# A change to a kernel

A Trainium2 kernel in raw Bass. Each change is traced through the code before it is run; then its result is given, and at the end why.

## The inputs

The reference program's inputs, by name, type and shape:

~~~text
x: float32 [3125, 32]
src: int32 [100000]
dst: int32 [100000]
edge_attr_4: float32 [100000, 4]
edge_weight: float32 [100000]
L2_gnn_conv_w: float32 [3, 8, 32, 32]
L2_gnn_conv_b: float32 [3, 8, 32]
L2_gnn_wc: float32 [3, 3, 32]
L2_gnn_bg: float32 [3, 4, 32]
L3_gnn_W1: float32 [64, 64]
L3_gnn_b1: float32 [64]
L3_gnn_W2: float32 [64, 128]
L3_gnn_b2: float32 [128]
L3_gnn_W3: float32 [128, 64]
L3_gnn_b3: float32 [64]
L3_gnn_W4: float32 [64, 32]
L3_gnn_b4: float32 [32]
~~~

## The kernel

This version passes the check below. Parts that the changes do not touch are left out, as marked.

~~~python
from contextlib import ExitStack, contextmanager
import concourse.bass as bass
from concourse import mybir
F32, I32, U32, BF16 = mybir.dt.float32, mybir.dt.int32, mybir.dt.uint32, mybir.dt.bfloat16
I16, U8 = mybir.dt.int16, mybir.dt.uint8
ALU, ACT, AX = mybir.AluOpType, mybir.ActivationFunctionType, mybir.AxisListType
N, E, D = 3125, 100000, 32
P = 128
HI = -(-N // P)
NPAD = HI * P
RUN = -(-(N + E) // P)
DMA_TILES, HOT_TILES = 21, 16
CT = DMA_TILES + HOT_TILES
SETS = (DMA_TILES, DMA_TILES, DMA_TILES - HOT_TILES)
CHUNKS = -(-(RUN + 1) // CT)
COLS = CHUNKS * CT
HOT = HOT_TILES * P
BANK = 512
HOT_BANKS = HOT // BANK
RING, ACT_RING = 8, 3
# ... lines 21 to 26 stand in the diff
ID_BITS = 17
ID_MASK = (1 << ID_BITS) - 1
KEY_BIAS = 64
# ... lines 30 to 33 left out
DST_BLOCKS = 5
DST_GROUPS = HI // DST_BLOCKS
DST_NODES = DST_BLOCKS * P
BUCKETS = DST_GROUPS * HI
FILLS = BUCKETS + 3 * DST_GROUPS
TILE, QUADS, STEPS1 = BANK, 4, 58
SUBS = TILE // P
TILES = QUADS * STEPS1
SLOTS = TILES * TILE
PER = SLOTS // P
SUBTILES, STEP_SUBS = TILES * SUBS, QUADS * SUBS
CHUNK = QUADS * TILE
FILLER = BUCKETS * P + KEY_BIAS
TABLE_BLOCKS = HI
BLOCK_BITS, BLOCK_BYTES = 5, 4 * D * 2
GROUP_BIT = SUBS * BLOCK_BITS
assert HI % DST_BLOCKS == 0 and E + BUCKETS * (P - 1) + DST_GROUPS * (TILE - P) <= SLOTS
assert EF + FILLS <= SORT and FILLER < 16256
def expected_step(i):
    first, last = (b * (E // BUCKETS + P // 2) // TILE for b in (i, i + 1))
# ... lines 54 to 69 left out
def program(nc, x, src, dst, edge_weight, conv_w, conv_b, wc, bg, W1, b1, W2, b2, W3, b3, W4, b4, out):
# ... lines 71 to 90 left out
    hot_index_dram = nc.dram_tensor("hot_index_dram", [len(SETS), CHUNKS * HOT_TILES, P], I16, kind="Internal").ap()
# ... lines 92 to 105 left out
    def chain(engine, sem):
        count = [0]
        def link(instruction):
            count[0] += 1
            instruction.then_inc(sem, 1)
            engine.wait_ge(sem, count[0])
        return link
    with ctx:
        def sb(name, shape, dt=F32, stack=ctx):
            return stack.enter_context(nc.sbuf_tensor(name, shape, dt))
        dst_col = sb("dst_col", [P, SUBTILES])
        w_col = sb("w_col", [P, SUBTILES])
# ... lines 118 to 120 left out
        end_row = [None, sb("end_row1", [P, HI], U32)]
        fix_row = [None, sb("fix_row1", [P, 1], U32)]
        whole = [None, sb("whole1", [D, P])]
        best_row = sb("best_row", [P, BUCKETS], U32)
        bucket_steps = sb("bucket_steps", [1, BUCKETS], I32)
# ... lines 126 to 131 stand in the diff
        ends = sb("ends", [P, HI, D])
        spare = sb("spare", [P, HI, D])
        parts = sb("parts", [P, TABLE_BLOCKS, 4, D], BF16)
        stat = sb("stat", [P, 4, HI])
        node_f = sb("node_f", [P, HI])
        minus_node = sb("minus_node", [P, HI])
        identity = sb("identity", [P, P])
        sum_parts = sb("sum_parts", [SPLIT, D], BF16)
        minus_parts = sb("minus_parts", [SPLIT, D], BF16)
        def split_rows(link, of, cols=slice(0, HI)):
            left, of = spare[:, cols, :], of[:, cols, :]
# ... lines 143 to 147 left out
        with ExitStack() as own:
# ... lines 149 to 154 left out
            with phase("loaded", "iota_done", "padded", "vec", "keyed", "x_cleared", "stored") as (
# ... lines 156 to 170 left out
                def _(pool):
# ... lines 172 to 174 left out
                    pool.affine_select(out=identity[:, :], in_=identity[:, :], compare_op=ALU.not_equal, fill=1.0,
                                       base=0, pattern=[[-1, P]], channel_multiplier=1).then_inc(padded, 1)
# ... lines 177 to 240 left out
        with ExitStack() as own:
# ... lines 242 to 245 left out
            turned = own.enter_context(nc.psum_tensor("turned", [P, SORT], F32))
            load_t = own.enter_context(nc.psum_tensor("load_t", [P, SORT], F32))
# ... lines 248 to 276 left out
            def sort_tensor(pe, turn_ready, turned_done, copied, swapped=None, load_turned=None, load_moved=None):
                for n in range(turns):
                    pe.wait_ge(turn_ready, n + 1)
                    if n:
                        pe.wait_ge(copied, n)
                    turn_blocks(turned, ping[0]).then_inc(turned_done, 1)
                    if swapped:
                        pe.wait_ge(swapped, STAGES_BEFORE[n])
                        if n:
                            pe.wait_ge(load_moved, n)
                        turn_blocks(load_t, load[STAGES_BEFORE[n] % 2]).then_inc(load_turned, 1)
# ... lines 288 to 369 left out
            key_rows = sb("key_rows", [STEPS1, QUADS, TILE], I32, own)
            weight_rows = sb("weight_rows", [STEPS1, QUADS, TILE], F32, own)
# ... lines 372 to 384 left out
            count0 = sb("count0", [P, BUCKETS], F32, own)
            fill = sb("fill", [P, BUCKETS], F32, own)
            fill_int = sb("fill_int", [P, BUCKETS], I32, own)
            filled = sb("filled", [P, BUCKETS], F32, own)
            base = sb("base", [P, BUCKETS + 1], F32, own)
# ... lines 390 to 406 left out
            tmp = sb("tmp", [P, COLS], F32, own)
            hot_cols = sb("hot_cols", [P, 1, HOTS], F32, own)
            hot_rows = sb("hot_rows", [P, 1, len(HOT_PARTS), P], I16, own)
            ends_in = [sb(f"ends_in{o}", [P, EF], I32, own) for o in range(2)]
            low = sb("low", [P, EF], I32, own)
            high = sb("high", [P, EF], I32, own)
            low16 = sb("low16", [P, EF], BF16, own)
            high16 = sb("high16", [P, EF], BF16, own)
            EB = 20
# ... lines 416 to 435 stand in the diff
            hist = own.enter_context(nc.psum_tensor("hist", [P, BANK], F32))
            sums = own.enter_context(nc.psum_tensor("sums", [P, BANK], F32))
            full_t = own.enter_context(nc.psum_tensor("full_t", [P, BANK], F32))
            out_of_order = [of[:, :].bitcast(I32) for of in (hist, full_t)]
            hot_t = [own.enter_context(nc.psum_tensor(f"hot_t{i}", [P, BANK], F32)) for i in range(1)]
# ... lines 441 to 459 stand in the diff
                    sp.dma_start(ends_in[1][0:EP, :], dst.rearrange("(p f) -> p f", p=EP)).then_inc(ends_loaded, 16)
                    sp.dma_start(w_in[0:EP, :], edge_weight.rearrange("(p f) -> p f", p=EP)).then_inc(ends_loaded, 16)
# ... lines 462 to 466 left out
                    sp.dma_start(keys_dram[0, :, EF:EF + FILLS], fill_shifted[:, :]).then_inc(fills_out, 16)
# ... lines 468 to 470 left out
                    sp.wait_ge(swapped, len(STAGE_BITS))
# ... lines 472 to 483 left out
                    for q in range(QUADS - 1):
                        at = (q + 1) * STEPS1 * TILE - 1
# ... lines 486 to 505 left out
                def _(pool):
                    pool.iota(ramp[:, :], [[1, P]], base=0, channel_multiplier=0,
                              allow_small_or_imprecise_dtypes=True).then_inc(const_done, 1)
                    pool.iota(node_f[:, :], [[P, HI]], base=0, channel_multiplier=1,
                              allow_small_or_imprecise_dtypes=True).then_inc(const_done, 1)
                    pool.iota(slot_ramp[:, :], [[1, COLS]], base=0, channel_multiplier=0,
                              allow_small_or_imprecise_dtypes=True).then_inc(const_done, 1)
                    pool.iota(part_f[:, :], [[0, 1]], base=0, channel_multiplier=1,
                              allow_small_or_imprecise_dtypes=True).then_inc(const_done, 1)
                    pool.memset(ones[:, :], 1.0).then_inc(const_done, 1)
                    pool.iota(bucket_key[:, :], [[P, BUCKETS]], base=P - 1 + KEY_BIAS - FILLER, channel_multiplier=0,
                              allow_small_or_imprecise_dtypes=True).then_inc(const_done, 1)
                    pool.iota(part_c[:, :], [[P, 3]], base=P, channel_multiplier=1,
                              allow_small_or_imprecise_dtypes=True).then_inc(const_done, 1)
                    pool.wait_ge(const_done, 7)
                    pool.affine_select(out=upto[:, :], in_=ones[:, :], compare_op=ALU.is_ge, fill=0.0,
                                       base=0, pattern=[[1, P]], channel_multiplier=-1).then_inc(const_done, 1)
# ... lines 523 to 564 stand in the diff
                    sort_scalar_loaded(act, turned_done0, copied0, load_ready, swapped, kept, load_turned, load_moved)
                    def move_columns(to, of, moved):
                        for half in range(2):
                            of_half = to.rearrange("p (k h i) -> p h i k", h=2, i=STEP_SUBS // 2)[:, half, :, :]
                            act.activation(of_half, of[:, half * BANK:half * BANK + STEP_SUBS // 2 * STEPS1].rearrange("p (i k) -> p i k", k=STEPS1),
                                           ACT.Copy).then_inc(moved, 1)
                    act.wait_ge(key_rows_turned, 1)
                    move_columns(col_key[:, :].bitcast(F32), turned, key_cols_moved)
                    act.wait_ge(load_cols_turned, 1)
                    move_columns(w_col[:, :], load_t, load_cols_moved)
# ... lines 575 to 582 stand in the diff
                    V = nc.vector
                    V.memset(slot_key[1][:, RUN + 1:COLS], 0)
                    V.memset(before_key[:, :], 0)
                    V.memset(zero_rows[:, :], 0.0).then_inc(cleared, 1)
                    def slots_by_dst():
# ... lines 588 to 602 left out
                        link(V.tensor_scalar(f1[:, :], part_f[:, :], float(COLS), None, ALU.mult))
                        link(V.tensor_tensor(fix_row[1][:, :], f1[:, :], first[:, :], ALU.add))
                        link(V.tensor_copy(tmp[:, D:2 * D], full[:, 0:1].broadcast_to([P, D])))
# ... lines 606 to 629 stand in the diff
                        link(V.tensor_copy(count0[:, :], hist[:, 0:BUCKETS]))
                        V.drain().then_inc(count_ready, 1)
                        dve.wait_ge(sums_done, 1)
# ... lines 633 to 639 left out
                        for of in (fill, filled):
                            last = by_group(of[:, :])[:, :, HI - 1]
# ... lines 642 to 647 left out
                        for c in range(3):
                            at = fill_key[:, BUCKETS + c * DST_GROUPS:BUCKETS + (c + 1) * DST_GROUPS]
# ... lines 650 to 697 left out
                    def slots_by_group():
# ... lines 699 to 734 left out
                        V.drain().then_inc(root_rows_ready, 1)
                    dve.wait_ge(const_done, 8)
# ... lines 737 to 743 left out
                    for g in range(2, DST_GROUPS):
                        link(V.scalar_tensor_tensor(high16[0:EP, :], ends_in[1][0:EP, :], float(g * DST_NODES), high16[0:EP, :], ALU.is_ge, ALU.add))
                    link(V.scalar_tensor_tensor(high16[0:EP, :], high16[0:EP, :], float(HI), high[0:EP, :], ALU.mult, ALU.add))
# ... lines 747 to 795 stand in the diff
        gathered = staged = own_row = value = result = None
        def chunk_buffers(stack, n):
# ... lines 798 to 809 left out
        def layer_norm(dve, link, norm_ready, norm_root, count, to, of):
            V = nc.vector
            mean, var = stat[:, 0, :], stat[:, 1, :]
            link(V.tensor_reduce(mean, of, AX.X, ALU.add))
            link(V.tensor_scalar(mean, mean, 1.0 / D, None, ALU.mult))
            link(V.tensor_tensor(to, of, mean.unsqueeze(2).broadcast_to([P, HI, D]), ALU.subtract))
            link(V.tensor_tensor(spare[:, :, :], to, to, ALU.mult))
            link(V.tensor_reduce(var, spare[:, :, :], AX.X, ALU.add))
            link(V.tensor_scalar(var, var, 1.0 / D, EPS, ALU.mult, ALU.add))
            V.drain().then_inc(norm_ready, 1)
            dve.wait_ge(norm_root, count)
            link(V.reciprocal(stat[:, 3, :], stat[:, 2, :]))
            link(V.tensor_tensor(to, to, stat[:, 3, :].unsqueeze(2).broadcast_to([P, HI, D]), ALU.mult))
# ... lines 823 to 825 left out
        def gather_chunk(pool, o, k, chunk_in, used, share):
            if k >= 2:
                pool.wait_ge(used, k - 1)
            for t in dma_columns(k, share):
                at = k * CT + t
# ... lines 831 to 907 left out
        BEFORE, REST = BANK - P, DST_GROUPS * BANK
        with ExitStack() as own:
# ... lines 910 to 913 left out
            dst_kept = [sb(f"dst_kept{i}", [P, len(KEPT_SUBS), DST_NODES], BF16, own) for i in range(3)]
            def one_hot_of(n):
                c, i = divmod(n, STEP_SUBS)
# ... lines 917 to 939 stand in the diff
                        if k < STEPS1:
                            if k >= 2:
                                sp.wait_ge(source_ready, k - 1)
                            sp.dma_start(index_rows[k % 2][:, :], step_row(step_src_dram, k)).then_inc(src_in[k % 2], 16)
                        if k % 8 == 4 and k // 8 < QUADS:
                            q = k // 8
                            of_quad = slot_inside_dram[q * STEPS1 * TILE:(q + 1) * STEPS1 * TILE]
                            sp.dma_start(joined[q * D:(q + 1) * D, :, :].rearrange("p k s -> p (k s)"), of_quad.partition_broadcast(D)).then_inc(joined_in, 16)
# ... lines 948 to 960 left out
                def _(pe):
# ... lines 962 to 969 left out
                    def sources_of(m):
                        number = numbers[m]
                        return [table[:, bass.ds(((number // (1 << (j * BLOCK_BITS))) % (1 << BLOCK_BITS) * BLOCK_BYTES).with_bounds(
                            min_val=0, max_val=(HI - 1) * BLOCK_BYTES, guaranteed_mod_val=0, out_of_modulus=BLOCK_BYTES), SPLIT * 2)].bitcast(BF16)
# ... lines 974 to 984 stand in the diff
                            h = i * DST_BLOCKS + r if i < DST_GROUPS else (r + 1) * DST_BLOCKS - 1
                            at = BEFORE - r * P
                            nc.tensor.matmul(bank(i), own_rows(h), identity16[:, at:at + BANK], start=(r == 0), stop=False)
# ... lines 988 to 990 left out
                    for k in range(STEPS1 + 1):
                        c = k - 1
                        for q in range(QUADS):
                            m = k * QUADS + q
                            t = m - QUADS
                            if m < TILES:
# ... lines 997 to 1000 left out
                                for j in range(SUBS):
                                    i = q * SUBS + j
                                    last = nc.tensor.matmul(rows_found[:, j * SPLIT:(j + 1) * SPLIT], source[k % 3][:, i * P:(i + 1) * P], sources[j],
                                                            start=True, stop=True)
# ... lines 1005 to 1010 stand in the diff
                                    i = q * SUBS + j
                                    n = c * STEP_SUBS + i
                                    pe.wait_ge(hot_ready, n + 1)
                                    nc.tensor.matmul(to[0], found[c % 2][:, i, :], one_hot_of(n)[:, 0:BANK], start=False, stop=False)
                                    nc.tensor.matmul(to[1], found[c % 2][:, i, :], one_hot_of(n)[:, BANK:DST_NODES], start=False, stop=False).then_inc(added, 1)
# ... lines 1016 to 1025 left out
                                        pe.lower_ap(a)
                    for i in range(DST_GROUPS + 2):
                        nc.tensor.matmul(bank(i), own_rows(0), identity16[:, BANK:2 * BANK], start=False, stop=True).then_inc(closed, 1)
# ... lines 1029 to 1037 stand in the diff
                        k, q = divmod(m, QUADS)
# ... lines 1039 to 1051 stand in the diff
                    link = chain(dve, vec)
                    V = nc.vector
# ... lines 1054 to 1060 stand in the diff
                            dve.wait_ge(src_in[k % 2], 16 * (k // 2 + 1))
                            if k >= 3:
                                dve.wait_ge(made_out[k % 3], 16 * (k // 3))
                                dve.wait_ge(tile_found, (k - 2) * QUADS)
                            V.tensor_scalar(source[k % 3][:, :], index_rows[k % 2][:, :], node_f[:, 0:1], None, ALU.is_equal).then_inc(source_ready, 1)
                        c = k - 1
                        for n in range(c * STEP_SUBS, (c + 1) * STEP_SUBS) if c >= 0 else ():
                            i = n - c * STEP_SUBS
                            if i == KEPT_SUBS[0] and c >= 3:
                                dve.wait_ge(kept_out[c % 3], 16 * (c // 3))
                                dve.wait_ge(added, (c - 2) * STEP_SUBS)
                            r = c * len(MADE_SUBS) + MADE_SUBS.index(i) - HOTS1 if i in MADE_SUBS else -1
                            if r >= 0:
                                c_was, was = divmod(r, len(MADE_SUBS))
                                dve.wait_ge(added, c_was * STEP_SUBS + MADE_SUBS[was] + 1)
# ... lines 1076 to 1085 stand in the diff
            index_rows = [sb(f"dst_rows{i}", [P, 2, CHUNK], I16, own) for i in range(2)]
            source = [sb(f"source{i}", [P, 2, CHUNK], BF16, own) for i in range(2)]
            factor = [sb(f"factor{i}", [P, TILE], F32, own) for i in range(3)]
# ... lines 1089 to 1091 left out
            best = [sb(f"best{i}", [P, TILE], F32, own) for i in range(2)]
            best_out = [sb(f"best_out{i}", [P, TILE], F32, own) for i in range(3)]
# ... lines 1094 to 1099 stand in the diff
            GROUP = HI // GROUPS
            AHEAD = 2
# ... lines 1102 to 1111 left out
            def load_factor(sp, k, factor_in):
                sp.dma_start(factor[k % 3][:, :], step_weight_dram[k].unsqueeze(1).broadcast_to([QUADS, D, TILE])).then_inc(factor_in[k % 3], 16)
# ... lines 1114 to 1117 left out
            with phase("index_in0", "index_in1", "source_in0", "source_in1", "factor_in0", "factor_in1", "hot_ready",
# ... lines 1119 to 1134 left out
                def _(dve):
                    link = chain(dve, vec)
# ... lines 1137 to 1142 stand in the diff
                            make_hot(k, b, hot_ready)
            with nc.Fori(0, 10, hint_back_edge=True):
                with phase("vec", "index_in0", "index_in1", "source_in0", "source_in1", "factor_in0", "factor_in1", "factor_in2",
                           "hot_ready", "tile_done", "tile_moved", "sum_done", "risen_ready", "best_ready", "turned_ready",
# ... lines 1147 to 1152 left out
                    ends_in = (ends_in0, ends_in1, ends_in2, ends_in3, ends_in4)
# ... lines 1154 to 1338 left out
        GW = len(GATES) * D
        with ExitStack() as own:
            BEFORE = BANK - P
# ... lines 1342 to 1378 left out
            rows_found = own.enter_context(nc.psum_tensor("rows_found", [P, BANK], F32))
            REST = DST_GROUPS * BANK
            with nc.Fori(0, 3, hint_back_edge=True) as layer:
                with phase("vec", "weights_in", "bias_ready", "source_in0", "source_in1", "source_in2", "tile_found", "tile_moved", "found_used",
                           "weighed_ready", "part_ready", "message_ready", "hot_ready", "added", "closed", "flat_ready", "gates_done", "act_done", "out_ready", "out_done", "kept_in0", "kept_in1", "kept_in2") as (
                        block, vec, weights_in, bias_ready, source_in0, source_in1, source_in2, tile_found, tile_moved, found_used,
                        weighed_ready, part_ready, message_ready, hot_ready, added, closed, flat_ready, gates_done, act_done, out_ready, out_done, kept_in0, kept_in1, kept_in2):
# ... lines 1386 to 1609 left out
        NS = len(STEPS)
        with ExitStack() as own:
# ... lines 1612 to 1631 left out
            acc = own.enter_context(nc.psum_tensor("acc3", [P, BANK], F32))
            ps0 = own.enter_context(nc.psum_tensor("ps0", [P, BANK], F32))
            ps1 = own.enter_context(nc.psum_tensor("ps1", [P, BANK], F32))
            ps2 = [own.enter_context(nc.psum_tensor(f"ps2_{i}", [P, BANK], F32)) for i in range(2)]
            ps3 = own.enter_context(nc.psum_tensor("ps3", [P, BANK], F32))
            ps4 = [own.enter_context(nc.psum_tensor(f"ps4_{i}", [P, BANK // D, D], F32)) for i in range(2)]
# ... lines 1638 to 1885 left out
~~~

## The check

Each version is built for the chip and then run in the instruction-level simulator with its race detector on. The run must end, and the outputs must be finite and agree with the reference within bounds. A version can fail by a data race, a semaphore race, a deadlock, NaN or inf, wrong values, a read of memory that it has not written, or a refusal by the build. The simulator fills memory that was never written with NaN and refuses most reads of bytes that still belong to an earlier tile.

## Change 1, to the kernel above

~~~diff
--- before.py
+++ after.py
@@ -21,6 +21,7 @@
 ACT_BLOCKS = (8, 16, 24)
 DVE_BLOCKS = tuple(b for b in range(HI) if b not in ACT_BLOCKS)
 SPLIT = 3 * D
+MARKED, OUT = SPLIT + 4, D + 4
 EP, EF = 125, 800
 SORT = 1024
 LOG_F, LOG_N = 10, 17
@@ -126,6 +127,7 @@
         tile_info = sb("tile_info", [1, TILES], I32)
         crossing = sb("crossing", [P, QUADS - 1, HI])
         degree = sb("degree", [P, HI])
+        degree_sums = sb("degree_sums", [P, 2 * HI])
         inv_root = sb("inv_root", [P, HI])
         state = sb("state", [P, HI, D])
         rows = sb("rows", [P, HI, D])
@@ -416,20 +418,12 @@
             one_low = sb("one_low", [P, 2, EB, P], BF16, own)
             one_high = sb("one_high", [P, 2, EB, BUCKETS], BF16, own)
             w_in = sb("w_in_order", [P, EF], F32, own)
-            w_parts = sb("w_parts", [P, 3, EF], BF16, own)
             ramp = sb("ramp", [P, P], F32, own)
             ramp16 = sb("ramp16", [P, P], BF16, own)
             slot_ramp = sb("slot_ramp", [P, COLS], F32, own)
             part_f = sb("part_f", [P, 1], F32, own)
             upto = sb("upto", [P, P], F32, own)
             ones = sb("ones", [P, P], F32, own)
-            count = sb("count", [P, HI], F32, own)
-            total = sb("total", [P, HI], F32, own)
-            cum = sb("cum", [P, HI + 1], F32, own)
-            last_at = sb("last_at", [P, HI], F32, own)
-            t0 = sb("t0", [P, HI], F32, own)
-            t1 = sb("t1", [P, HI], F32, own)
-            run = sb("run", [P, HI], I32, own)
             first = sb("first", [P, 1], F32, own)
             full = sb("full", [P, 1], F32, own)
             f1 = sb("f1", [P, 1], F32, own)
@@ -441,19 +435,16 @@
             with phase("sort_in0", "turn_ready0", "turned_done0", "copied0", "keys_out0", "sort_in1", "turn_ready1", "turned_done1", "copied1", "keys_out1",
                        "keys_in0", "keys_in1", "key_rows_in", "key_rows_turned", "key_cols_moved", "ends_loaded", "const_done", "vec", "cleared", "zeros_out",
                        "hot_ready", "hot_used", "count_ready", "sums_done", "full_ready", "full_turned",
-                       "cols_ready", "cols_turned", "index_ready", "index_out", "root_ready", "root_done",
+                       "cols_ready", "cols_turned", "index_ready", "index_out",
                        "filled_ready", "fills_out", "slots_ready", "slots_out", "load_ready", "swapped", "kept", "load_turned", "load_moved", "loads_out", "load_rows_in",
                        "load_cols_turned", "load_cols_moved", "dst_ready", "positive", "rooted", "root_rows_ready", "rows_out") as (
                     block, sort_in0, turn_ready0, turned_done0, copied0, keys_out0, sort_in1, turn_ready1, turned_done1, copied1, keys_out1,
                     keys_in0, keys_in1, key_rows_in, key_rows_turned, key_cols_moved, ends_loaded, const_done, vec, cleared, zeros_out,
                     hot_ready, hot_used, count_ready, sums_done, full_ready, full_turned,
-                    cols_ready, cols_turned, index_ready, index_out, root_ready, root_done,
+                    cols_ready, cols_turned, index_ready, index_out,
                     filled_ready, fills_out, slots_ready, slots_out, load_ready, swapped, kept, load_turned, load_moved, loads_out, load_rows_in,
                     load_cols_turned, load_cols_moved, dst_ready, positive, rooted, root_rows_ready, rows_out):
                 steps = EF // EB
-                def buckets_of(o, n):
-                    cols = BUCKETS if not o else 4 * HI
-                    return one_high[0:EP, n % 2, :, 0:cols]
                 @block.sync
                 def _(sp):
                     sp.dma_start(ends_in[0][0:EP, :], src.rearrange("(p f) -> p f", p=EP)).then_inc(ends_loaded, 16)
@@ -523,42 +514,33 @@
                 @block.tensor
                 def _(pe):
                     pe.wait_ge(const_done, 8)
-                    for o in range(2):
-                        if o:
-                            pe.wait_ge(full_ready, 1)
-                            nc.tensor.transpose(full_t[0:D, P:2 * P], tmp[:, D:2 * D], identity[:, :]).then_inc(full_turned, 1)
-                        cols = (BUCKETS, HI)[o]
-                        for s in range(steps):
-                            n = o * steps + s
-                            pe.wait_ge(hot_ready, n + 1)
-                            if o and not s:
-                                pe.wait_ge(count_ready, 1)
-                            columns = buckets_of(o, n)
-                            for f in range(EB):
-                                last = nc.tensor.matmul(hist[:, 0:(BUCKETS, 4 * HI)[o]], one_low[0:EP, n % 2, f, :], columns[:, f, :],
-                                                        start=(s == 0 and f == 0), stop=(s == steps - 1 and f == EB - 1))
-                            last.then_inc(hot_used, 1)
-                        pe.wait_ge(count_ready, o + 1)
-                        counts = (count0, count)[o]
-                        nc.tensor.matmul(sums[:, 0:cols], upto[:, :], counts[:, :], start=True, stop=True)
-                        nc.tensor.matmul(sums[:, cols:2 * cols], ones[:, :], counts[:, :], start=True, stop=True).then_inc(sums_done, 1)
-                        if not o:
-                            sort_tensor(pe, turn_ready0, turned_done0, copied0, swapped, load_turned, load_moved)
-                            def turn_rows(to, of):
-                                for i in range(STEP_SUBS):
-                                    half, at = divmod(i, STEP_SUBS // 2)
-                                    q, j = divmod(i, SUBS)
-                                    last = nc.tensor.transpose(to[:, half * BANK + at * STEPS1:half * BANK + (at + 1) * STEPS1],
-                                                               of[:, q, j * P:(j + 1) * P].bitcast(F32), identity[0:STEPS1, 0:STEPS1])
-                                return last
-                            pe.wait_ge(key_rows_in, 16 * QUADS)
-                            pe.wait_ge(copied0, turns)
-                            turn_rows(turned, key_rows).then_inc(key_rows_turned, 1)
-                            pe.wait_ge(load_rows_in, 16 * QUADS)
-                            pe.wait_ge(load_moved, turns)
-                            turn_rows(load_t, weight_rows).then_inc(load_cols_turned, 1)
-                            pe.wait_ge(key_cols_moved, 2)
-                            sort_tensor(pe, turn_ready1, turned_done1, copied1)
+                    for n in range(steps):
+                        pe.wait_ge(hot_ready, n + 1)
+                        for f in range(EB):
+                            last = nc.tensor.matmul(hist[:, 0:BUCKETS], one_low[0:EP, n % 2, f, :], one_high[0:EP, n % 2, f, :],
+                                                    start=(n == 0 and f == 0), stop=(n == steps - 1 and f == EB - 1))
+                        last.then_inc(hot_used, 1)
+                    pe.wait_ge(count_ready, 1)
+                    nc.tensor.matmul(sums[:, 0:BUCKETS], upto[:, :], count0[:, :], start=True, stop=True)
+                    nc.tensor.matmul(sums[:, BUCKETS:2 * BUCKETS], ones[:, :], count0[:, :], start=True, stop=True).then_inc(sums_done, 1)
+                    sort_tensor(pe, turn_ready0, turned_done0, copied0, swapped, load_turned, load_moved)
+                    def turn_rows(to, of):
+                        for i in range(STEP_SUBS):
+                            half, at = divmod(i, STEP_SUBS // 2)
+                            q, j = divmod(i, SUBS)
+                            last = nc.tensor.transpose(to[:, half * BANK + at * STEPS1:half * BANK + (at + 1) * STEPS1],
+                                                       of[:, q, j * P:(j + 1) * P].bitcast(F32), identity[0:STEPS1, 0:STEPS1])
+                        return last
+                    pe.wait_ge(key_rows_in, 16 * QUADS)
+                    pe.wait_ge(copied0, turns)
+                    turn_rows(turned, key_rows).then_inc(key_rows_turned, 1)
+                    pe.wait_ge(load_rows_in, 16 * QUADS)
+                    pe.wait_ge(load_moved, turns)
+                    turn_rows(load_t, weight_rows).then_inc(load_cols_turned, 1)
+                    pe.wait_ge(key_cols_moved, 2)
+                    sort_tensor(pe, turn_ready1, turned_done1, copied1)
+                    pe.wait_ge(full_ready, 1)
+                    nc.tensor.transpose(full_t[0:D, P:2 * P], tmp[:, D:2 * D], identity[:, :]).then_inc(full_turned, 1)
                     turn_hot_index(pe, 1, hot_cols, hot_t, cols_ready, cols_turned)
                 @block.scalar
                 def _(act):
@@ -575,8 +557,6 @@
                     act.wait_ge(positive, 1)
                     act.activation(root_rows[:, :, :], root_rows[:, :, :], ACT.Sqrt).then_inc(rooted, 1)
                     sort_scalar(act, turned_done1, copied1)
-                    act.wait_ge(root_ready, 1)
-                    act.activation(stat[:, 2, :], stat[:, 1, :], ACT.Sqrt).then_inc(root_done, 1)
                 @block.vector
                 def _(dve):
                     link = chain(dve, vec)
@@ -606,24 +586,17 @@
                         V.drain().then_inc(full_ready, 1)
                         dve.wait_ge(full_turned, 1)
                         link(V.tensor_copy(whole[1][:, :], full_t[0:D, P:2 * P]))
-                    def histogram(o):
-                        for s in range(steps):
-                            n = o * steps + s
+                    def histogram():
+                        for n in range(steps):
                             if n >= 2:
                                 dve.wait_ge(hot_used, n - 1)
-                            part = slice(s * EB, (s + 1) * EB)
-                            cols = (BUCKETS, HI)[o]
+                            part = slice(n * EB, (n + 1) * EB)
                             V.tensor_tensor(one_low[0:EP, n % 2, :, :], low16[0:EP, part].unsqueeze(2).broadcast_to([EP, EB, P]),
                                             ramp16[0:EP, :].unsqueeze(1).broadcast_to([EP, EB, P]), ALU.is_equal)
-                            columns = buckets_of(o, n)
-                            link(V.tensor_tensor(columns[:, :, 0:cols], high16[0:EP, part].unsqueeze(2).broadcast_to([EP, EB, cols]),
-                                                 ramp16[0:EP, 0:cols].unsqueeze(1).broadcast_to([EP, EB, cols]), ALU.is_equal))
-                            if o:
-                                for i in range(3):
-                                    link(V.tensor_tensor(columns[:, :, (1 + i) * HI:(2 + i) * HI], columns[:, :, 0:HI],
-                                                         w_parts[0:EP, i, part].unsqueeze(2).broadcast_to([EP, EB, HI]), ALU.mult))
+                            link(V.tensor_tensor(one_high[0:EP, n % 2, :, :], high16[0:EP, part].unsqueeze(2).broadcast_to([EP, EB, BUCKETS]),
+                                                 ramp16[0:EP, 0:BUCKETS].unsqueeze(1).broadcast_to([EP, EB, BUCKETS]), ALU.is_equal))
                             V.drain().then_inc(hot_ready, 1)
-                        dve.wait_ge(hot_used, (o + 1) * steps)
+                        dve.wait_ge(hot_used, steps)
                     def by_group(of):
                         return of.rearrange("p (g h) -> p g h", g=DST_GROUPS)
                     def fill_buckets():
@@ -747,49 +720,13 @@
                     link(V.memset(load[0][:, :], 0.0))
                     link(V.tensor_copy(load[0][0:EP, 0:EF], w_in[0:EP, :]))
                     V.drain().then_inc(load_ready, 1)
-                    histogram(0)
+                    histogram()
                     fill_buckets()
                     sort_vector(dve, link, sort_in0, turn_ready0, copied0, swapped, kept)
                     slots_by_group()
                     sort_vector(dve, link, sort_in1, turn_ready1, copied1)
                     dve.wait_ge(keys_in1, 16)
                     slots_by_dst()
-                    for i in range(3):
-                        link(V.tensor_copy(w_parts[0:EP, i, :], w_in[0:EP, :]))
-                        link(V.tensor_tensor(w_in[0:EP, :], w_in[0:EP, :], w_parts[0:EP, i, :], ALU.subtract))
-                    link(V.tensor_scalar(low[0:EP, :], ends_in[1][0:EP, :], P - 1, None, ALU.bitwise_and))
-                    link(V.tensor_scalar(high[0:EP, :], ends_in[1][0:EP, :], 7, None, ALU.logical_shift_right))
-                    V.tensor_copy(low16[0:EP, :], low[0:EP, :])
-                    link(V.tensor_copy(high16[0:EP, :], high[0:EP, :]))
-                    histogram(1)
-                    link(V.tensor_copy(count[:, :], hist[:, 0:HI]))
-                    V.drain().then_inc(count_ready, 1)
-                    link(V.tensor_copy(degree[:, :], count[:, :]))
-                    link(V.tensor_reduce(stat[:, 0, :], hist[:, HI:4 * HI].rearrange("p (a h) -> p h a", a=3), AX.X, ALU.add))
-                    link(V.tensor_scalar(stat[:, 0, :], stat[:, 0, :], 1.0, None, ALU.add))
-                    link(V.tensor_scalar(stat[:, 1, :], stat[:, 0, :], 1e-30, None, ALU.max))
-                    V.drain().then_inc(root_ready, 1)
-                    dve.wait_ge(root_done, 1)
-                    link(V.reciprocal(stat[:, 3, :], stat[:, 2, :]))
-                    link(V.tensor_scalar(stat[:, 0, :], stat[:, 0, :], 0.0, None, ALU.is_gt))
-                    link(V.tensor_tensor(inv_root[:, :], stat[:, 3, :], stat[:, 0, :], ALU.mult))
-                    dve.wait_ge(sums_done, 2)
-                    link(V.tensor_copy(total[:, :], sums[:, HI:2 * HI]))
-                    link(V.memset(cum[:, 0:1], 0.0))
-                    link(V.memset(t0[:, :], 1.0))
-                    link(V.tensor_tensor_scan(cum[:, 1:HI + 1], t0[:, :], total[:, :], 0.0, ALU.mult, ALU.add))
-                    link(V.tensor_tensor(last_at[:, :], sums[:, 0:HI], cum[:, 0:HI], ALU.add))
-                    link(V.tensor_tensor(last_at[:, :], last_at[:, :], node_f[:, :], ALU.add))
-                    link(V.tensor_scalar(last_at[:, :], last_at[:, :], float(P * RUN - 1), None, ALU.min))
-                    link(V.tensor_scalar(run[:, :], last_at[:, :], 1.0 / RUN, None, ALU.mult))
-                    link(V.tensor_scalar(t0[:, :], run[:, :], -float(RUN), None, ALU.mult))
-                    link(V.tensor_tensor(t0[:, :], t0[:, :], last_at[:, :], ALU.add))
-                    link(V.tensor_scalar(t1[:, :], t0[:, :], 0.0, None, ALU.is_lt))
-                    link(V.tensor_scalar(t0[:, :], t0[:, :], float(RUN), None, ALU.is_ge))
-                    link(V.tensor_tensor(t0[:, :], t0[:, :], t1[:, :], ALU.subtract))
-                    link(V.tensor_tensor(t0[:, :], t0[:, :], run[:, :], ALU.add))
-                    link(V.tensor_scalar(t0[:, :], t0[:, :], float(COLS - RUN), 1.0, ALU.mult, ALU.add))
-                    link(V.tensor_tensor(end_row[1][:, :], t0[:, :], last_at[:, :], ALU.add))
                     read_sources(dve, link, 1, (1,), own_node, tmp, hot_cols, hot_rows, hot_t, cols_ready, cols_turned, index_ready)
         marks = ExitStack()
         joined = sb("joined", [P, STEPS1, TILE], U8, marks)
@@ -917,23 +854,37 @@
                 if i in KEPT_SUBS:
                     return dst_kept[c % 3][:, KEPT_SUBS.index(i), :]
                 return dst_hot[(c * len(MADE_SUBS) + MADE_SUBS.index(i)) % HOTS1][:, :]
-            found = [sb(f"found_first{i}", [P, STEP_SUBS, SPLIT], BF16, own) for i in range(2)]
+            found = [sb(f"found_first{i}", [P, STEP_SUBS, MARKED], BF16, own) for i in range(2)]
             identity16 = sb("identity16_first", [P, 2 * BANK], BF16, own)
-            flat_first = sb("flat_first", [SPLIT, NPAD], F32, own)
-            sum_f = sb("sum_f", [SPLIT, D], F32, own)
+            marks_col = sb("marks_col", [P, SUBTILES, 4], BF16, own)
+            w_left = sb("w_left", [P, SUBTILES], F32, own)
+            flat_first = sb("flat_first", [MARKED, NPAD], F32, own)
+            sum_f = sb("sum_f", [MARKED, OUT], F32, own)
+            node_sums = sb("node_sums", [P, HI, OUT], F32, own)
+            upto_first = sb("upto_first", [P, P], F32, own)
+            ones_first = sb("ones_first", [P, P], F32, own)
             sums = own.enter_context(nc.psum_tensor("sums_first", [P, 7 * BANK], F32))
             rows_found = own.enter_context(nc.psum_tensor("rows_found_first", [P, BANK], F32))
             with phase("vec", "norm_ready", "norm_root", "const_done", "ident_ready", "src_in0", "src_in1", "source_ready",
                        "made_out0", "made_out1", "made_out2", "tile_found", "tile_moved", "hot_ready", "added", "closed", "flat_ready", "rest_ready",
-                       "rows_done", "rows_moved", "joined_in", "kept_out0", "kept_out1", "kept_out2") as (
+                       "parted", "marks_ready", "marked", "rows_done", "rows_moved", "root_ready", "root_done", "degree_ready", "degree_summed", "joined_in", "kept_out0", "kept_out1", "kept_out2") as (
                     block, vec, norm_ready, norm_root, const_done, ident_ready, src_in0, src_in1, source_ready,
                     made_out0, made_out1, made_out2, tile_found, tile_moved, hot_ready, added, closed, flat_ready, rest_ready,
-                    rows_done, rows_moved, joined_in, kept_out0, kept_out1, kept_out2):
+                    parted, marks_ready, marked, rows_done, rows_moved, root_ready, root_done, degree_ready, degree_summed, joined_in, kept_out0, kept_out1, kept_out2):
                 kept_out = (kept_out0, kept_out1, kept_out2)
                 src_in, made_out = (src_in0, src_in1), (made_out0, made_out1, made_out2)
                 @block.gpsimd
                 def _(pool):
                     pool.iota(node_row[:, :], [[1, DST_NODES]], base=0, channel_multiplier=0).then_inc(const_done, 1)
+                    pool.memset(ones_first[:, :], 1.0).then_inc(const_done, 1)
+                    pool.wait_ge(const_done, 2)
+                    pool.affine_select(out=upto_first[:, :], in_=ones_first[:, :], compare_op=ALU.is_ge, fill=0.0,
+                                       base=0, pattern=[[1, P]], channel_multiplier=-1).then_inc(const_done, 1)
+                    pool.wait_ge(marks_ready, 1)
+                    for k in range(STEPS1):
+                        if k >= 2:
+                            pool.wait_ge(added, (k - 1) * STEP_SUBS)
+                        pool.tensor_copy(found[k % 2][:, :, SPLIT:MARKED], marks_col[:, k * STEP_SUBS:(k + 1) * STEP_SUBS, :]).then_inc(marked, 1)
                 @block.sync
                 def _(sp):
                     for k in range(STEPS1 + 2):
@@ -974,11 +925,11 @@
                             for j in range(SUBS)]
                     def sums_of(m):
                         group = (numbers.pop(m) // (1 << GROUP_BIT)).with_bounds(min_val=0, max_val=DST_GROUPS - 1)
-                        return (sums[0:SPLIT, bass.ds(group * BANK, BANK)], sums[0:SPLIT, REST:REST + DST_GROUPS * P][:, bass.ds(group * P, P)])
+                        return (sums[0:MARKED, bass.ds(group * BANK, BANK)], sums[0:MARKED, REST:REST + DST_GROUPS * P][:, bass.ds(group * P, P)])
                     def own_rows(h):
-                        return parts[:, h, 0:3, :].rearrange("p s c -> p (s c)")
+                        return parts[:, h, :, :].rearrange("p s c -> p (s c)")
                     def bank(i):
-                        return sums[0:SPLIT, i * BANK:(i + 1) * BANK]
+                        return sums[:, i * BANK:(i + 1) * BANK]
                     pe.wait_ge(ident_ready, 1)
                     for i in range(DST_GROUPS + 1):
                         for r in range(BANK // P):
@@ -1005,6 +956,8 @@
                                 last.then_inc(tile_found, 1)
                             if t >= 0:
                                 pe.wait_ge(tile_moved, t + 1)
+                                if not q:
+                                    pe.wait_ge(marked, c + 1)
                             to, to_next = to_next, None
                             for j in range(SUBS):
                                 if t >= 0:
@@ -1029,9 +982,13 @@
                     pe.wait_ge(flat_ready, 1)
                     pe.wait_ge(rest_ready, 1)
                     for h in range(HI):
-                        b, at = divmod(h, BANK // D)
-                        last = nc.tensor.matmul(sums[:, b * BANK + at * D:b * BANK + (at + 1) * D], flat_first[:, h * P:(h + 1) * P], sum_f[:, :], start=True, stop=True)
+                        b, at = divmod(h, BANK // OUT)
+                        last = nc.tensor.matmul(sums[:, b * BANK + at * OUT:b * BANK + (at + 1) * OUT], flat_first[:, h * P:(h + 1) * P], sum_f[:, :], start=True, stop=True)
                     last.then_inc(rows_done, 1)
+                    pe.wait_ge(const_done, 3)
+                    pe.wait_ge(degree_ready, 1)
+                    nc.tensor.matmul(sums[:, 2 * BANK:2 * BANK + HI], upto_first[:, :], degree[:, :], start=True, stop=True)
+                    nc.tensor.matmul(sums[:, 2 * BANK + HI:2 * BANK + 2 * HI], ones_first[:, :], degree[:, :], start=True, stop=True).then_inc(degree_summed, 1)
                 @block.scalar
                 def _(act):
                     for m in range(TILES):
@@ -1039,13 +996,17 @@
                         if not q and k >= 2:
                             act.wait_ge(added, (k - 1) * STEP_SUBS)
                         act.wait_ge(tile_found, m + 1)
-                        act.activation(found[k % 2][:, q * SUBS:(q + 1) * SUBS, :], rows_found[:, 0:SUBS * SPLIT].rearrange("p (i c) -> p i c", c=SPLIT),
+                        act.activation(found[k % 2][:, q * SUBS:(q + 1) * SUBS, 0:SPLIT], rows_found[:, 0:SUBS * SPLIT].rearrange("p (i c) -> p i c", c=SPLIT),
                                        ACT.Copy).then_inc(tile_moved, 1)
                     act.wait_ge(closed, DST_GROUPS + 2)
                     of_rest = flat_first[:, :].rearrange("c (g n) -> c g n", g=DST_GROUPS)[:, :, BANK:DST_NODES]
-                    act.activation(of_rest, sums[0:SPLIT, REST:REST + DST_GROUPS * P].rearrange("c (g n) -> c g n", g=DST_GROUPS), ACT.Copy).then_inc(rest_ready, 1)
+                    act.activation(of_rest, sums[0:MARKED, REST:REST + DST_GROUPS * P].rearrange("c (g n) -> c g n", g=DST_GROUPS), ACT.Copy).then_inc(rest_ready, 1)
                     act.wait_ge(rows_done, 1)
-                    act.activation(ends[:, :, :].rearrange("p h c -> p (h c)"), sums[:, 0:HI * D], ACT.Copy).then_inc(rows_moved, 1)
+                    for b in range(2):
+                        h, n = b * (BANK // OUT), min(BANK // OUT, HI - b * (BANK // OUT))
+                        act.activation(node_sums[:, h:h + n, :].rearrange("p h c -> p (h c)"), sums[:, b * BANK:b * BANK + n * OUT], ACT.Copy).then_inc(rows_moved, 1)
+                    act.wait_ge(root_ready, 1)
+                    act.activation(inv_root[:, :], inv_root[:, :], ACT.Sqrt).then_inc(root_done, 1)
                     root(act, norm_ready, norm_root, 1)
                 @block.vector
                 def _(dve):
@@ -1054,7 +1015,15 @@
                     link(V.memset(identity16[:, :], 0.0))
                     link(V.tensor_copy(identity16[:, BEFORE:BANK], identity[:, :]))
                     V.drain().then_inc(ident_ready, 1)
-                    link(V.tensor_copy(sum_f[:, :], sum_parts[:, :]))
+                    link(V.memset(sum_f[:, :], 0.0))
+                    V.tensor_copy(sum_f[0:SPLIT, 0:D], sum_parts[:, :])
+                    link(V.tensor_copy(sum_f[SPLIT:MARKED, D:OUT], identity[SPLIT:MARKED, SPLIT:MARKED]))
+                    V.memset(marks_col[:, :, 0], 1.0)
+                    link(V.tensor_copy(marks_col[:, :, 1], w_col[:, :]))
+                    link(V.tensor_tensor(w_left[:, :], w_col[:, :], marks_col[:, :, 1], ALU.subtract))
+                    link(V.tensor_copy(marks_col[:, :, 2], w_left[:, :]))
+                    link(V.tensor_tensor(marks_col[:, :, 3], w_left[:, :], marks_col[:, :, 2], ALU.subtract))
+                    V.drain().then_inc(marks_ready, 1)
                     dve.wait_ge(const_done, 1)
                     for k in range(STEPS1 + 1):
                         if k < STEPS1:
@@ -1076,10 +1045,22 @@
                             V.tensor_scalar(one_hot_of(n), node_row[:, :], dst_col[:, n:n + 1], None, ALU.is_equal).then_inc(hot_ready, 1)
                     dve.wait_ge(closed, DST_GROUPS + 2)
                     for g in range(DST_GROUPS):
-                        V.tensor_copy(flat_first[:, g * DST_NODES:g * DST_NODES + BANK], sums[0:SPLIT, g * BANK:(g + 1) * BANK])
+                        V.tensor_copy(flat_first[:, g * DST_NODES:g * DST_NODES + BANK], sums[0:MARKED, g * BANK:(g + 1) * BANK])
                     V.drain().then_inc(flat_ready, 1)
-                    dve.wait_ge(rows_moved, 1)
-                    layer_norm(dve, link, norm_ready, norm_root, 1, state[:, :, :], ends[:, :, :])
+                    dve.wait_ge(rows_moved, 2)
+                    V.tensor_copy(degree[:, :], node_sums[:, :, D])
+                    link(V.tensor_reduce(stat[:, 0, :], node_sums[:, :, D + 1:OUT], AX.X, ALU.add))
+                    V.drain().then_inc(degree_ready, 1)
+                    link(V.tensor_scalar(stat[:, 0, :], stat[:, 0, :], 1.0, None, ALU.add))
+                    link(V.tensor_scalar(inv_root[:, :], stat[:, 0, :], 1e-30, None, ALU.max))
+                    V.drain().then_inc(root_ready, 1)
+                    link(V.tensor_scalar(stat[:, 0, :], stat[:, 0, :], 0.0, None, ALU.is_gt))
+                    dve.wait_ge(root_done, 1)
+                    link(V.reciprocal(inv_root[:, :], inv_root[:, :]))
+                    link(V.tensor_tensor(inv_root[:, :], inv_root[:, :], stat[:, 0, :], ALU.mult))
+                    dve.wait_ge(degree_summed, 1)
+                    link(V.tensor_copy(degree_sums[:, :], sums[:, 2 * BANK:2 * BANK + 2 * HI]))
+                    layer_norm(dve, link, norm_ready, norm_root, 1, state[:, :, :], node_sums[:, :, 0:D])
                     link(V.tensor_copy(rows[:, :, :], state[:, :, :]))
                     split_rows(link, rows[:, :, :])
         with ExitStack() as own:
@@ -1094,6 +1075,11 @@
             group_best = sb("group_best", [P, DST_GROUPS, HI, D], F32, own)
             cross_best = sb("cross_best", [P, HI, D], F32, own)
             pick = sb("pick", [P, QUADS - 1, P], F32, own)
+            cum = sb("cum", [P, HI + 1], F32, own)
+            last_at = sb("last_at", [P, HI], F32, own)
+            run = sb("run", [P, HI], I32, own)
+            t0 = sb("t0", [P, HI], F32, own)
+            t1 = sb("t1", [P, HI], F32, own)
             acc = [own.enter_context(nc.psum_tensor(f"acc1_{i}", [P, 2 * TILE], F32)) for i in range(3)]
             rise = [own.enter_context(nc.psum_tensor(f"rise{i}", [P, TILE], F32)) for i in range(2)]
             GROUPS = 5
@@ -1137,6 +1123,22 @@
                     dve.wait_ge(lane_ready, 1)
                     for q in range(QUADS - 2, -1, -1):
                         link(nc.vector.tensor_scalar(pick[:, q, :], pick[:, 0, :], float(q * D + D - 1), None, ALU.is_equal))
+                    V = nc.vector
+                    link(V.memset(cum[:, 0:1], 0.0))
+                    link(V.memset(t0[:, :], 1.0))
+                    link(V.tensor_tensor_scan(cum[:, 1:HI + 1], t0[:, :], degree_sums[:, HI:2 * HI], 0.0, ALU.mult, ALU.add))
+                    link(V.tensor_tensor(last_at[:, :], degree_sums[:, 0:HI], cum[:, 0:HI], ALU.add))
+                    link(V.tensor_tensor(last_at[:, :], last_at[:, :], node_f[:, :], ALU.add))
+                    link(V.tensor_scalar(last_at[:, :], last_at[:, :], float(P * RUN - 1), None, ALU.min))
+                    link(V.tensor_scalar(run[:, :], last_at[:, :], 1.0 / RUN, None, ALU.mult))
+                    link(V.tensor_scalar(t0[:, :], run[:, :], -float(RUN), None, ALU.mult))
+                    link(V.tensor_tensor(t0[:, :], t0[:, :], last_at[:, :], ALU.add))
+                    link(V.tensor_scalar(t1[:, :], t0[:, :], 0.0, None, ALU.is_lt))
+                    link(V.tensor_scalar(t0[:, :], t0[:, :], float(RUN), None, ALU.is_ge))
+                    link(V.tensor_tensor(t0[:, :], t0[:, :], t1[:, :], ALU.subtract))
+                    link(V.tensor_tensor(t0[:, :], t0[:, :], run[:, :], ALU.add))
+                    link(V.tensor_scalar(t0[:, :], t0[:, :], float(COLS - RUN), 1.0, ALU.mult, ALU.add))
+                    link(V.tensor_tensor(end_row[1][:, :], t0[:, :], last_at[:, :], ALU.add))
                     dve.wait_ge(index_in[PAIRS1 % 2], 16)
                     for k in range(STEPS1, STEPS1 + AHEAD):
                         for b in range(DST_BLOCKS):
~~~

### Trace

1. Hunks in order.
 - Constants MARKED = 100, OUT = 36.
 - New persistent `degree_sums` [P, 50].
 - Sort phase: `w_parts`, `count` … `run` dropped, semaphores `root_ready`/`root_done` dropped.
 - PE, ACT and DVE of that phase: the second histogram, its sums and its root go; the `full_t` transpose moves after the second sort.
 - First-sum phase: `found` widened to 100 columns; new `marks_col`, `w_left`, `node_sums`, `upto_first`, `ones_first`; new semaphores; new Pool copies.
 - PE there: outputs of 100 rows, opening of 128 rows, a `marked` wait, rows of 36 columns, degree sums in bank 2.
 - ACT and DVE there: narrower write of `found`, two row moves, a Sqrt, the degree code.
 - Next phase: `cum` … `t1` declared and `end_row[1]` computed there.

2. Sort phase, counts. BUCKETS = 5*25 = 125, steps = 800/20 = 40. PE waits `hot_ready` n+1; DVE waits `hot_used` n-1 from n = 2, so slot n % 2 is free once step n-2 is consumed: n = 2 waits 1, n = 20 waits 19, n = 39 waits 38. The end waits 40, exactly the number of increments. `hot_ready` follows a drain, which covers the unlinked `one_low` write. `count_ready` and `sums_done` are now met once each; their second waits left with the block.

3. Does moving the transpose create a cycle? `slots_by_dst` runs on DVE after both sorts, increments `full_ready`, then waits `full_turned`. PE now runs `sort_tensor(... copied1)`, then `wait_ge(full_ready, 1)`, then the transpose, then the hot-index turns. DVE's calls have that same order. ACT's removed `root_ready` wait goes with its removed increment. No cycle.

4. Space. `marks_col` is 928*4*2 = 7424 bytes, `w_left` 3712, `node_sums` 3600, `upto_first` and `ones_first` 1024, `found` +256, small ones besides: about 16 KiB per partition in the first-sum phase. The dimensions of the kept and made one-hots are left out, so a total cannot be formed. PSUM stays at 7 + 1 = 8 banks.

5. Pool copies against PE and ACT. Pool at k waits `added >= (k-1)*16` from k = 2. For k = 2 that is 16: step 0, the last user of `found[0]`, is finished. For k = 30 it is 464, all of steps 0 to 28. For k = 57 it is 896, steps 0 to 55. ACT writes columns 0:96 and Pool 96:100, disjoint bytes. PE takes step c at k = c+1 and, at q = 0, waits `marked >= c+1` before any read; Pool's c+1st increment is exactly step c. Pool's k = 57 needs only step 55, so there is no cycle. `marks_col` is complete behind `V.drain().then_inc(marks_ready, 1)`.

6. Could `dve.wait_ge(const_done, 1)` be met by the memset rather than the iota? Both are Pool instructions, each core takes its shares in order, and the Trainium skill's GPSIMD page says an instruction completes only when all eight cores are done. The iota therefore completes no later than the memset, and its increment is first. The affine_select waits for 2, and PE waits for 3. Closed.

7. Semantics of the marks. Slots that fill up a bucket have keys `P-1 + KEY_BIAS + 128*b`, which name a possible source row, so the unweighted feature sum in the passing code could only be right if their destination matches no `node_row` entry. The same one-hot multiplies the mark 1.0, so fillers count zero. `w_col` is filled for all 928 columns by the two `move_columns` halves (8*58 each, order k, h, i, which is n = k*16 + i). `load[0]` is memset to 0 first, so filler weights should be finite. Whether the left-out lines of `slots_by_group` alter `w_col` is not shown. Three bf16 parts recover fp32 closely: link, subtract, link, subtract.

8. The opening. `own_rows(h)` now spans `parts[:, h, :, :]`, 128 columns, and `bank(i)` 128 rows. Rows 96 to 99 start from `parts[:, h, 3, 0:4]`. The printed lines show no writer of slot 3; `split_rows` and the first phase are left out. If it is zero, the counts start at zero and `+ 1.0` later supplies the self loop. If it was never written, the opening reads memory that it has not written, and so does the closing matmul, even with the zero half of `identity16`. The edit brings no memset, so correctness depends on one already present. This stays open as the largest doubt.

9. Accumulation flags. Opening with start on r = 0 covers all four quadrants of each bank; later 100-row matmuls with start=False add into bits set there. The PSUM page of the Trainium skill makes the bits per quadrant and column, and 96..99 lie in the opened fourth quadrant. Lines 988 to 990, which presumably treat bank 6, are left out.

10. Rows. 512 // 36 = 14: h = 0 at column 0, h = 13 at 468..503, h = 14 at 512, h = 24 at 512+360..512+395. No output crosses a bank. ACT moves 14*36 = 504 then 11*36 = 396 columns, matching. PE waits `flat_ready` and `rest_ready`, so all earlier reads of banks 0 to 6 are over. `sum_f` is [100, 36]: memset linked, then disjoint blocks 0:96 by 0:32 and 96:100 by 32:36 from `identity[96:100, 96:100]`. Partition 96 begins a quadrant for both operands. The unlinked copy is drained before `flat_ready`.

11. Degree chain. DVE waits `rows_moved` 2; copies column 32 to `degree`, reduces 33:36, drains, increments `degree_ready`. PE, past `rows_done`, writes bank 2 (columns 0:25 and 25:50) while ACT is done with banks 0 and 1. The second start clears bits, not data. DVE reads bank 2 after `degree_summed`, on the last PE instruction. ACT's Sqrt of `inv_root` in place runs between `root_ready` (drained) and `root_done`; meanwhile DVE touches only `stat[:, 0, :]`. ACT then reaches `root(...)` and DVE `layer_norm`, in matching order.

12. `layer_norm` reads `node_sums[:, :, 0:D]`, fp32 with row step 36, which its broadcast subtract accepts. `ends` is no longer written here; its next printed writer is not visible, nor any reader that needed the old value.

13. Next phase. `degree_sums` holds prefix counts in 0:25 and totals in 25:50, the halves that the scan and the add use. Every instruction is linked. `cum[:, 0]` is memset before the add. `end_row[1]` is completed before the Fori; no printed line reads it earlier.

14. Weighing. All visible waits, counts, banks and shapes close. The riskiest new access is the read of `parts[:, h, 3, :]` in the opening; no printed line closes it, and unwritten bytes there would show as an unwritten read. The closest hazard that does close is Pool's write into `found`, through `pool.wait_ge(added, (k - 1) * STEP_SUBS)` and `pe.wait_ge(marked, c + 1)`. The deliberate widening to four slots suggests that the fourth is already zero. The forecast is a pass, with that doubt and space as the remainder.

Verdict before the run: it passes the check (chance of passing: 68 in 100).

### Result

The version passed the check. It also gave the right result on a Trainium2 chip.

## Why change 1 passed

A near version failed with a data race:

~~~text
PsumBankConflict: PSUM bank conflict (core 0): Activation READ(sums_first) and the earlier DVE READ(sums_first) both use PSUM bank 0, partitions 0-31, and nothing orders them: the earlier instruction is DVE instruction #2401 and engine Activation is only synchronized with DVE instructions through #2399.
Prior Instruction I-22295 : DVE TensorReduce out=[dt.float32@stat_set:[[100, 128], [1, 14]]] in=[dt.float32@sums_first_set+33:[[3584, 128], [36, 14], [1, 3]]] op=AluOpType.add axis=AxisListType.X  update:S[vec]++1
[cut]
~~~

From that version to this one:

~~~diff
--- before.py
+++ after.py
@@ -861,4 +861,5 @@
             flat_first = sb("flat_first", [MARKED, NPAD], F32, own)
             sum_f = sb("sum_f", [MARKED, OUT], F32, own)
+            node_sums = sb("node_sums", [P, HI, OUT], F32, own)
             upto_first = sb("upto_first", [P, P], F32, own)
             ones_first = sb("ones_first", [P, P], F32, own)
@@ -1004,5 +1005,5 @@
                     for b in range(2):
                         h, n = b * (BANK // OUT), min(BANK // OUT, HI - b * (BANK // OUT))
-                        act.activation(ends[:, h:h + n, :], sums[:, b * BANK:b * BANK + n * OUT].rearrange("p (h c) -> p h c", c=OUT)[:, :, 0:D], ACT.Copy).then_inc(rows_moved, 1)
+                        act.activation(node_sums[:, h:h + n, :].rearrange("p h c -> p (h c)"), sums[:, b * BANK:b * BANK + n * OUT], ACT.Copy).then_inc(rows_moved, 1)
                     act.wait_ge(root_ready, 1)
                     act.activation(inv_root[:, :], inv_root[:, :], ACT.Sqrt).then_inc(root_done, 1)
@@ -1047,10 +1048,7 @@
                         V.tensor_copy(flat_first[:, g * DST_NODES:g * DST_NODES + BANK], sums[0:MARKED, g * BANK:(g + 1) * BANK])
                     V.drain().then_inc(flat_ready, 1)
-                    dve.wait_ge(rows_done, 1)
-                    for b in range(2):
-                        h, n = b * (BANK // OUT), min(BANK // OUT, HI - b * (BANK // OUT))
-                        of_nodes = sums[:, b * BANK:b * BANK + n * OUT].rearrange("p (h c) -> p h c", c=OUT)
-                        V.tensor_copy(degree[:, h:h + n], of_nodes[:, :, D])
-                        link(V.tensor_reduce(stat[:, 0, h:h + n], of_nodes[:, :, D + 1:OUT], AX.X, ALU.add))
+                    dve.wait_ge(rows_moved, 2)
+                    V.tensor_copy(degree[:, :], node_sums[:, :, D])
+                    link(V.tensor_reduce(stat[:, 0, :], node_sums[:, :, D + 1:OUT], AX.X, ALU.add))
                     V.drain().then_inc(degree_ready, 1)
                     link(V.tensor_scalar(stat[:, 0, :], stat[:, 0, :], 1.0, None, ALU.add))
@@ -1063,6 +1061,5 @@
                     dve.wait_ge(degree_summed, 1)
                     link(V.tensor_copy(degree_sums[:, :], sums[:, 2 * BANK:2 * BANK + 2 * HI]))
-                    dve.wait_ge(rows_moved, 2)
-                    layer_norm(dve, link, norm_ready, norm_root, 1, state[:, :, :], ends[:, :, :])
+                    layer_norm(dve, link, norm_ready, norm_root, 1, state[:, :, :], node_sums[:, :, 0:D])
                     link(V.tensor_copy(rows[:, :, :], state[:, :, :]))
                     split_rows(link, rows[:, :, :])
~~~

The place most easily broken is the handover after `rows_done`. Banks 0 and 1 hold the 36-column node rows, and two engines need them: ACT for the features, DVE for the marks.

In the near version both started from `rows_done` alone. ACT copied columns 0:32 of each row from `sums` into `ends`, while DVE read columns 32 to 35 straight from `sums`. The message names a DVE TensorReduce (#2401, offset 33, 14 rows of step 36, 3 columns: the first bank) against an Activation READ of bank 0, partitions 0-31, with ACT synchronized with DVE only through #2399. The Activation's text is cut; it is likely the `b = 0` move.

The rule is in the message, and the Trainium skill's PSUM page agrees: two engines on one bank and quadrant collide, reads against reads and disjoint columns included.

This version lets ACT alone read both banks, whole rows, into `node_sums` in SBUF. DVE's `dve.wait_ge(rows_moved, 2)` holds it until both moves finish, and `degree` and the reduce then read `node_sums`.

Later DVE reads bank 2 only after `degree_summed`, when ACT's printed PSUM reads are over. The earlier `flat_first` copies also split cleanly: DVE takes banks 0 to 4, ACT columns from 2560, banks 5 and 6.

The trace in hindsight. The forecast was right. One premise is false: steps 1 and 3 say that the `full_t` transpose moves after the second sort, but in the old code the `o = 0` pass already ended with `sort_tensor(pe, turn_ready1, turned_done1, copied1)`, and the transpose came at the start of the `o = 1` pass. Only its place in the text moved, so step 3's finding of no cycle stands.

Steps 10 and 11 follow the deciding lines (504 then 396 columns, DVE waiting for `rows_moved` 2), but never ask whether ACT and DVE could read one bank together. Step 14 instead names `parts[:, h, 3, :]` and the writes into `found` as the closest risks, so the central hazard is closed only in passing.

The pass settles step 8's doubt for the simulator: slot 3 did not bring NaN or an unwritten read, and the values agreed. Step 4's space doubt is settled too, since the build accepted it. Step 7's filler keys and untouched `w_col`, and step 9's bank 6, rested on left-out lines. The correct chip result is reported separately.

To carry over. When a PSUM result gains extra columns for a second engine, check whether both engines start reading that bank from the same semaphore; disjoint columns and read-only access do not make that safe, whereas one reader moving the rows to SBUF and a wait on all its moves does.
